# A change to a kernel

A Trainium2 kernel in Tile for eight cores. Each change is traced through the code before it is run; then its result is given, and at the end why.

## The inputs

From the reference program:

~~~python
kernel_name = 'mk_vit_tower_postln_d1_tok_img1024_r4_1ee1a2'
~~~

The reference program's inputs, by name, type and shape, before any split over the cores:

~~~text
x: bfloat16 [64, 3, 96, 96]
L0_tok_W: bfloat16 [256, 768]
L0_tok_b: bfloat16 [256]
L0_tok_cls_token: bfloat16 [1, 1, 256]
L0_tok_pos_enc: bfloat16 [1, 37, 256]
L0_attn_W_in: bfloat16 [1024, 256]
L0_attn_conv_w: bfloat16 [512, 1, 4]
L0_attn_conv_b: bfloat16 [512]
L0_attn_W_x: bfloat16 [33, 512]
L0_attn_W_dt: bfloat16 [512, 1]
L0_attn_b_dt: bfloat16 [512]
L0_attn_A_log: bfloat16 [512, 16]
L0_attn_D_param: bfloat16 [512]
L0_attn_W_out: bfloat16 [256, 512]
L0_ffn_gate_w: bfloat16 [32, 256]
L0_ffn_expert_gate: bfloat16 [32, 128, 256]
L0_ffn_expert_up: bfloat16 [32, 128, 256]
L0_ffn_expert_down: bfloat16 [32, 256, 128]
L0_ffn_shared_gate_w: bfloat16 [128, 256]
L0_ffn_shared_up_w: bfloat16 [128, 256]
L0_ffn_shared_down_w: bfloat16 [256, 128]
~~~

## The kernel

This version passes the check below.

~~~python
import concourse.bass as bass
import concourse.tile as tile
from concourse import mybir
F32 = mybir.dt.float32
F32R = mybir.dt.float32r
BF = mybir.dt.bfloat16
AF = mybir.ActivationFunctionType
OP = mybir.AluOpType
AX = mybir.AxisListType
NB, T = 8, 37
NT = NB * T
D, DI, S = 256, 512, 16
E, I = 32, 128
GROUPS = [(0, 4), (4, 8)]
NG = 4 * T
UNITS = [(0, 3), (3, 3), (6, 2), (8, 3), (11, 3), (14, 2)]
def input_shard_spec():
    return {"x": (("core_a", "core_b", "hbm"), None, None, None)}
def kernel(tc, ins, outs):
    nc = tc.nc
    ins = {k: v[tuple(slice(None) for _ in v.shape)] for k, v in ins.items()}
    out = outs[0][:, :, :]
    P = 128
    ctx = []
    def pool(**kw):
        cm = tc.tile_pool(**kw)
        p = cm.__enter__()
        ctx.append(cm)
        return p
    cst = pool(name="cst", bufs=1)
    drp = pool(name="drp", bufs=1, space=bass.MemoryType.DRAM)
    ps = pool(name="ps", bufs=2, space=bass.MemoryType.PSUM)
    psd = pool(name="psd", bufs=3, space=bass.MemoryType.PSUM)
    psy = pool(name="psy", bufs=2, space=bass.MemoryType.PSUM)
    psa = pool(name="psa", bufs=1, space=bass.MemoryType.PSUM)
    dap = pool(name="dap", bufs=1)
    fs = pool(name="fs", bufs=1)
    frc = tc.tile_pool(name="fr", bufs=1)
    fr = frc.__enter__()
    tags = {id(ps): "mm", id(psd): "dbu", id(psy): "y", id(psa): "acc"}
    rot = {"cyc": [ps, psd, psy, psd, ps, psd, psy, psa], "i": 0}
    def psum(shape, dt=F32, p=None):
        if p is None:
            p = rot["cyc"][rot["i"] % len(rot["cyc"])]
            rot["i"] += 1
        full = [128, 512] if dt == F32 else [128, 1024]
        tag = tags[id(p)]
        t = p.tile(full, dt, tag=tag, name=tag)
        n = 1
        for k in shape[1:]:
            n *= k
        v = t[0:shape[0], 0:n]
        if len(shape) == 3:
            v = v.rearrange("p (a b) -> p a b", b=shape[2])
        elif len(shape) == 4:
            v = v.rearrange("p (a b c) -> p a b c", b=shape[2], c=shape[3])
        return v
    mm = nc.tensor.matmul
    man = tc.manual_schedule()
    man.__enter__()
    x = ins["x"]
    idf = cst.tile([P, P], F32, name="idf")
    nc.vector.memset(idf[:], 0.0)
    nc.gpsimd.affine_select(out=idf[:], in_=idf[:], compare_op=OP.not_equal, fill=1.0, base=0,
                            pattern=[[-1, P]], channel_multiplier=1)
    xs = fr.tile([96, 3, 8, 96], BF, name="xs")
    for c in range(3):
        nc.sync.dma_start(out=xs[:, c].rearrange("p i w -> p (i w)"),
                          in_=x[:, c].rearrange("b (r i) w -> b r (i w)", i=8))
    cvr = fr.tile([P, 4, 4], BF, name="cvr")
    alog = fr.tile([P, 4, 16], BF, name="alog")
    wxs = fr.tile([33, 512], BF, name="wxs")
    sm = [fr.tile([P, 4], BF, name="sm%d" % j) for j in range(4)]
    def vec(n):
        a = ins[n]
        return a.rearrange("(k p) o -> p (k o)", p=P) if len(a.shape) == 2 else a.rearrange("(k p) -> p k", p=P)
    posb = fr.tile([97, 256], BF, name="posb")
    nc.vector.memset(posb[:], 0.0)
    with nc.allow_non_contiguous_dma("small per-channel vectors"):
        nc.scalar.dma_start(out=alog[:], in_=ins["L0_attn_A_log"].rearrange("(k p) s -> p k s", p=P))
        nc.gpsimd.dma_start(out=cvr[:], in_=ins["L0_attn_conv_w"].rearrange("(k p) o c -> p k (o c)", p=P))
        nc.gpsimd.dma_start(out=posb[0:37, :], in_=ins["L0_tok_pos_enc"][0])
        nc.gpsimd.dma_start(out=posb[64:65, :], in_=ins["L0_tok_b"].unsqueeze(0))
        nc.gpsimd.dma_start(out=posb[96:97, :], in_=ins["L0_tok_cls_token"][0])
        nc.gpsimd.dma_start(out=wxs[:], in_=ins["L0_attn_W_x"][:, :])
        nc.gpsimd.dma_start(out=sm[0][:], in_=vec("L0_attn_conv_b"))
        nc.gpsimd.dma_start(out=sm[1][:], in_=vec("L0_attn_W_dt"))
        nc.gpsimd.dma_start(out=sm[2][:], in_=vec("L0_attn_b_dt"))
        nc.gpsimd.dma_start(out=sm[3][:], in_=vec("L0_attn_D_param"))
    tokWT = fr.tile([P, 6, 256], BF, name="tokWT")
    winT = fr.tile([P, 2, 1024], BF, name="winT")
    woT = cst.tile([P, 4, 256], BF, name="woT")
    gwT = cst.tile([P, 2, 32], BF, name="gwT")
    nc.sync.dma_start_transpose(out=tokWT[:], in_=ins["L0_tok_W"][:, :])
    nc.sync.dma_start_transpose(out=winT[:], in_=ins["L0_attn_W_in"][:, :])
    nc.sync.dma_start_transpose(out=woT[:], in_=ins["L0_attn_W_out"][:, :])
    nc.sync.dma_start_transpose(out=gwT[:], in_=ins["L0_ffn_gate_w"][:, :])
    wgT = cst.tile([P, 2, 33, 128], BF, name="wgT")
    wuT = cst.tile([P, 2, 33, 128], BF, name="wuT")
    wdT = cst.tile([P, 33, 256], BF, name="wdT")
    EC = 4
    wjobs = []
    for e0 in range(0, E, EC):
        for w, n in ((wgT, "L0_ffn_expert_gate"), (wuT, "L0_ffn_expert_up")):
            wjobs.append((w[:, :, e0:e0 + EC, :].rearrange("p k e i -> p k (e i)"),
                          ins[n][e0:e0 + EC].rearrange("e i d -> (e i) d")))
        wjobs.append((wdT[:, e0:e0 + EC, :].rearrange("p e d -> p (e d)").unsqueeze(1),
                      ins["L0_ffn_expert_down"][e0:e0 + EC].rearrange("e d i -> (e d) i")))
    wjobs.append((wgT[:, :, 32, :], ins["L0_ffn_shared_gate_w"][:, :]))
    wjobs.append((wuT[:, :, 32, :], ins["L0_ffn_shared_up_w"][:, :]))
    wjobs.append((wdT[:, 32:33, :], ins["L0_ffn_shared_down_w"][:, :]))
    def wload(k):
        for _ in range(k):
            o_, i_ = wjobs.pop(0)
            nc.sync.dma_start_transpose(out=o_, in_=i_)
    wload(8)
    nhalf = cst.tile([P, 2], F32, name="nhalf")
    nc.gpsimd.memset(nhalf[:], -0.5)
    zb = fr.tile([P, 512], BF, name="zb")
    nc.vector.memset(zb[:], 0.0)
    pwm = psum([P, 512], F32, psa)
    def warm(n, cols=512):
        for _ in range(n):
            mm(pwm[:, 0:cols], lhsT=zb[:, 0:P], rhs=zb[:, 0:cols], start=True, stop=True, skip_group_check=True)
    warm(7)
    idb = cst.tile([P, P], BF, name="idb")
    nc.vector.tensor_copy(idb[:], idf[:])
    xdh = fr.tile([P, 4, 8, 40], BF, name="xdh")
    xdl = fr.tile([P, 4, 8, 40], BF, name="xdl")
    for t_ in (xdh, xdl):
        nc.vector.memset(t_[:].rearrange("p a b t -> p (a b) t")[:, :, 0:3], 0.0)
    oh = fr.tile([97, 8, 37], BF, name="oh")
    nc.vector.memset(oh[:], 0.0)
    nc.vector.tensor_copy(oh[0:37], idb[0:37, 0:37].unsqueeze(1).to_broadcast([37, 8, 37]))
    nc.vector.memset(oh[64:65, :, 1:37], 1.0)
    nc.vector.memset(oh[96:97, :, 0:1], 1.0)
    wxBC = fr.tile([P, 4, P], BF, name="wxBC")
    nc.vector.memset(wxBC[:], 0.0)
    A = cst.tile([P, 4, 16], F32, name="A")
    nc.scalar.activation(A[:], alog[:], AF.Exp)
    dmy = fr.tile([P, 2], F32, name="dmy")
    dA0 = [dap.tile([P, 1, 8, NG], F32, tag="dS", name="dS", bufs=2) for _ in range(2)]
    dAJ = {(dt, hf): dap.tile([P, 2, 8, NG], F32, tag="dJ", name="dJ", bufs=4) for dt in (1, 2) for hf in range(2)}
    for t_ in dA0 + list(dAJ.values()):
        nc.gpsimd.memset(t_[:].rearrange("p g s n -> p (g s n)").rearrange("p (x t) -> p x t", t=T)[:, :, 0:1], 0.0)
    maskT = fs.tile([111, 37, 16], BF, name="maskT")
    nc.gpsimd.memset(maskT[:], 0.0)
    for k in range(3):
        nc.gpsimd.affine_select(out=maskT[:], in_=maskT[:], compare_op=OP.not_equal, fill=1.0, base=-37 * k,
                                pattern=[[-1, 37], [0, 16]], channel_multiplier=1)
    xT = fr.tile([P, 6, 48, 6], BF, name="xT")
    xr = fr.tile([96, 3, 6, 8, 16], BF, name="xr")
    cv = fr.tile([P, 4, 4], F32, name="cv")
    dconv = fr.tile([P, 16, P], BF, name="dconv")
    for c in range(3):
        nc.vector.tensor_copy(xr[:, c], xs[:, c].rearrange("p i (n j) -> p n i j", j=16))
    nc.vector.tensor_copy(cv[:], cvr[:])
    for c in range(3):
        pt = psum([P, 6, 96], BF)
        for nw in range(6):
            nc.tensor.transpose(pt[:, nw, :], xr[:, c, nw].rearrange("p i j -> p (i j)"), idb[0:96, 0:96])
        src = pt.rearrange("p n (m q) -> p q m n", q=2)
        nc.scalar.copy(xT[:, 2 * c], src[:, 0])
        nc.vector.tensor_copy(xT[:, 2 * c + 1], src[:, 1])
    nc.scalar.activation(dmy[:], idf[:, 0:2], AF.Silu)
    h0h = cst.tile([P, 2, NT], BF, name="h0h")
    h0l = cst.tile([P, 2, NT], BF, name="h0l")
    for k in range(0, 8):
        nc.vector.tensor_scalar(dconv[:, k, :], idb[:], cv[:, k // 4, k % 4:k % 4 + 1], None, op0=OP.mult)
    for m in range(2):
        ph = psum([P, 8, 37])
        mm(ph, lhsT=posb[:, m * 128:(m + 1) * 128], rhs=oh[:], start=True, stop=False)
        for f in range(6):
            mm(ph[:, :, 1:37], lhsT=tokWT[:, f, m * 128:(m + 1) * 128],
               rhs=xT[:, f].rearrange("p (b h) w -> p b (h w)", b=8), start=False, stop=(f == 5))
        phf = ph.rearrange("p b t -> p (b t)")
        nc.scalar.copy(h0h[:, m], phf)
        nc.vector.tensor_tensor(h0l[:, m], phf, h0h[:, m], op=OP.subtract)
    warm(2)
    for k in range(8, 16):
        nc.vector.tensor_scalar(dconv[:, k, :], idb[:], cv[:, k // 4, k % 4:k % 4 + 1], None, op0=OP.mult)
    def inproj(ms, pools=(None,) * 4):
        pf = [psum([P, 8, 37], F32, pools[i]) for i in range(len(ms))]
        for i_, hh in enumerate((h0h, h0l)):
            for k in range(2):
                for p_, m in zip(pf, ms):
                    mm(p_.rearrange("p b t -> p (b t)"), lhsT=winT[:, k, m * 128:(m + 1) * 128], rhs=hh[:, k],
                       start=(i_ == 0 and k == 0), stop=(i_ == 1 and k == 1))
        return pf
    u = fs.tile([P, 4, NT], F32, name="u")
    uh = cst.tile([P, 4, NT], BF, name="uh")
    ul = cst.tile([P, 4, NT], BF, name="ul")
    smf = cst.tile([P, 4, 4], F32, name="smf")
    pwx = psum([P, 4, 34], BF)
    for k in range(4):
        nc.tensor.transpose(pwx[:, k, 0:33], wxs[:, k * 128:(k + 1) * 128], idb[0:33, 0:33])
    wxT = fr.tile([P, 4, P], BF, name="wxT")
    pxs = inproj([0, 1]) + inproj([2, 3])
    for dt in range(4):
        nc.scalar.copy(xdh[:, dt, :, 3:40], pxs[dt])
        nc.vector.tensor_tensor(xdl[:, dt, :, 3:40], pxs[dt], xdh[:, dt, :, 3:40], op=OP.subtract)
    nc.vector.tensor_copy(wxT[:], pwx[:, :, 0:1].to_broadcast([P, 4, P]))
    nc.vector.tensor_copy(wxBC[:, :, 0:16], pwx[:, :, 1:17])
    nc.vector.tensor_copy(wxBC[:, :, 32:48], pwx[:, :, 17:33])
    for j in range(4):
        nc.gpsimd.tensor_copy(smf[:, :, j], sm[j][:])
    nc.gpsimd.tensor_scalar(A[:], A[:], -1.0, None, op0=OP.mult)
    pBC = psum([P, NT], F32, psa)
    pdt = psum([P, NT], F32, psy)
    def conv(dt):
        pc = psum([P, 8, 37], F32, (psd, ps)[dt % 2])
        n = 0
        for xx in (xdh, xdl):
            for k in range(4):
                mm(pc, lhsT=dconv[:, dt * 4 + k, :], rhs=xx[:, dt, :, k:k + 37], start=(n == 0), stop=(n == 7))
                n += 1
        nc.scalar.activation(u[:, dt], pc.rearrange("p b t -> p (b t)"), AF.Silu, bias=smf[:, dt, 0:1])
        nc.vector.tensor_copy(uh[:, dt], u[:, dt])
        nc.vector.tensor_tensor(ul[:, dt], u[:, dt], uh[:, dt], op=OP.subtract)
    def xproj(k):
        for i_, uu in enumerate((uh, ul)):
            mm(pBC, lhsT=wxBC[:, k], rhs=uu[:, k], start=(i_ == 0 and k == 0), stop=(i_ == 1 and k == 3))
            mm(pdt, lhsT=wxT[:, k], rhs=uu[:, k], start=(i_ == 0 and k == 0), stop=(i_ == 1 and k == 3))
    conv(0)
    conv(1)
    conv(2)
    xproj(0)
    conv(3)
    xproj(1)
    xproj(2)
    xproj(3)
    nc.scalar.activation(dmy[:], idf[:, 0:2], AF.Softplus)
    CS = fr.tile([48, NT], F32, name="CS")
    BS = fr.tile([16, 8, 3, 37], BF, name="BS")
    pB = pBC[0:16, :].rearrange("p (b t) -> p b t", b=8)
    nc.scalar.copy(CS[32:48, :], pBC[32:48, :])
    nc.vector.tensor_copy(BS[:, :, 0, :], pB)
    nc.vector.tensor_tensor(BS[:, :, 2, :], pB, BS[:, :, 0, :], op=OP.subtract)
    nc.vector.tensor_copy(BS[:, :, 1, :], BS[:, :, 0, :])
    cdr = drp.tile([16, NT], F32, name="cdr")
    nc.sync.dma_start(out=cdr[:, :], in_=CS[32:48, :])
    Cb = cst.tile([P, 16, NT], F32, name="Cb")
    for s0, s1 in ((0, 2), (2, 6), (6, 11), (11, 16)):
        nc.sync.dma_start(out=Cb[:, s0:s1].rearrange("p s n -> p (s n)"),
                          in_=cdr[s0:s1, :].rearrange("s n -> (s n)").partition_broadcast(P))
    wload(len(wjobs))
    delta = cst.tile([P, 4, NT], F32, name="delta")
    for dt in range(4):
        nc.scalar.activation(delta[:, dt], pdt, AF.Softplus, bias=smf[:, dt, 2:3], scale=smf[:, dt, 1:2])
    pBT = psum([111, 8, 16], BF, ps)
    for b in range(8):
        nc.tensor.transpose(pBT[:, b, :], BS[:, b].rearrange("p k t -> p (k t)"), idb[0:16, 0:16])
    BT = fs.tile([111, 8, 16], BF, name="BT")
    bd = cst.tile([111, 8, 37, 16], BF, name="bd")
    def mkbd(eng, b):
        eng.tensor_tensor(bd[:, b], maskT[:], BT[:, b].unsqueeze(1).to_broadcast([111, 37, 16]), op=OP.mult)
    duSs = {}
    duT = cst.tile([111, 4, 8, P], BF, name="duT")
    def du_split(dt, e1, e2, e3):
        du = fs.tile([P, NT], F32, tag="du", name="du", bufs=1)
        d3 = du[:].rearrange("p (b t) -> p b t", b=8)
        duS = duSs[dt] = fs.tile([P, 8, 3, 37], BF, tag="duS", name="duS", bufs=1)
        e1.tensor_tensor(du[:], delta[:, dt], u[:, dt], op=OP.mult)
        e1.tensor_copy(duS[:, :, 0, :], d3)
        e2.tensor_tensor(duS[:, :, 1, :], d3, duS[:, :, 0, :], op=OP.subtract)
        e3.tensor_copy(duS[:, :, 2, :], duS[:, :, 0, :])
    def du_tr(dt, p=None, eng=None):
        pT = psum([111, 8, 128], BF, p)
        for b in range(8):
            nc.tensor.transpose(pT[:, b, :], duSs[dt][:, b].rearrange("p k t -> p (k t)"), idb[:])
        if eng is nc.scalar:
            nc.scalar.copy(duT[:, dt], pT)
        else:
            nc.vector.tensor_copy(duT[:, dt], pT)
    dD = cst.tile([P, 4, P], BF, name="dD")
    for dt in range(4):
        nc.gpsimd.tensor_scalar(dD[:, dt, :], idb[:], smf[:, dt, 3:4], None, op0=OP.mult)
    nc.vector.tensor_copy(BT[:], pBT)
    mkbd(nc.gpsimd, 2)
    mkbd(nc.gpsimd, 3)
    du_split(0, nc.vector, nc.vector, nc.vector)
    mkbd(nc.vector, 0)
    du_tr(0, psd)
    mkbd(nc.vector, 1)
    du_split(1, nc.vector, nc.vector, nc.vector)
    pzs = inproj([4, 5], (ps, ps)) + inproj([6, 7], (psy, psa))
    rot["cyc"] = [ps]
    def expg(dt, hf, g=None):
        d4 = delta[:, dt].rearrange("p (g b t) -> p g b t", g=2, t=T)[:, :, :, 1:37]
        t_ = dA0[hf] if dt == 0 else dAJ[dt, hf]
        v = t_[:].rearrange("p g s (b t) -> p g s b t", t=T)
        for s in range(8):
            sc_ = A[:, dt, hf * 8 + s:hf * 8 + s + 1]
            if dt == 0:
                nc.scalar.activation(v[:, 0, s, :, 1:37], d4[:, g], AF.Exp, scale=sc_)
            else:
                nc.scalar.activation(v[:, :, s, :, 1:37], d4, AF.Exp, scale=sc_)
    def dAv(g, dt, s0, ns):
        hf, so = divmod(s0, 8)
        t_ = dA0[hf][:, 0] if dt == 0 else dAJ[dt, hf][:, g]
        return t_[:, so:so + ns].rearrange("p s n -> p (s n)")
    sz = cst.tile([P, 4, NT], F32, name="sz")
    for hf in range(2):
        expg(0, hf, 0)
        for dt in (2 * hf, 2 * hf + 1):
            nc.scalar.activation(sz[:, dt], pzs[dt].rearrange("p b t -> p (b t)"), AF.Tanh, scale=0.5)
    for dt in (1, 2):
        expg(dt, 0)
        expg(dt, 1)
    yzs = {}
    for g, (b0, b1) in enumerate(GROUPS):
        n = (b1 - b0) * T
        yzs[g] = (cst.tile([P, 4, n], BF, name="yh%d" % g), cst.tile([P, 4, n], BF, name="yl%d" % g))
    units = []
    for g, (b0, b1) in enumerate(GROUPS):
        units += [(g, dt, s0, ns) for dt in range(4) for s0, ns in UNITS]
    N0 = sum(1 for u_ in units if u_[0] == 0)
    N = len(units)
    def scan_all(hooks):
        pds, hcs, pys, pend = {}, {}, {}, []
        def dbu(i):
            g, dt, s0, ns = units[i]
            b0, b1 = GROUPS[g]
            nb = b1 - b0
            pd = psum([P, ns, nb, T], F32, psd)
            for b in range(nb):
                mm(pd[:, :, b, :], lhsT=duT[:, dt, b0 + b], rhs=bd[:, b0 + b, :, s0:s0 + ns].rearrange("p t s -> p s t"),
                   start=True, stop=True)
            pds[i] = pd
        def fold(eng, i):
            hc, k = hcs[i]
            eng.tensor_tensor(hc[:, 0:k // 2], hc[:, 0:k // 2], hc[:, k // 2:k], op=OP.add)
            hcs[i] = (hc, k // 2)
        def ysum(i):
            g, dt, s0, ns = units[i]
            b0, b1 = GROUPS[g]
            n = (b1 - b0) * T
            if s0 == 0:
                py = pys[g, dt] = psum([P, n], F32, psy)
                for i_, uu in enumerate((uh, ul)):
                    mm(py, lhsT=dD[:, dt], rhs=uu[:, dt, b0 * T:b1 * T], start=(i_ == 0), stop=False)
            py = pys[g, dt]
            hc, k = hcs.pop(i)
            last = s0 + ns == S
            for s in range(k):
                mm(py, lhsT=idf[:], rhs=hc[:, s], start=False, stop=(last and s == k - 1))
            if last:
                def fin_():
                    yh, yl = yzs[g]
                    yz = wk.tile([P, n], F32, tag="yz", name="yz", bufs=1)
                    nc.vector.scalar_tensor_tensor(yz[:], py, 0.5, sz[:, dt, b0 * T:b1 * T], op0=OP.mult, op1=OP.mult)
                    nc.vector.tensor_copy(yh[:, dt], yz[:])
                    nc.vector.tensor_tensor(yl[:, dt], yz[:], yh[:, dt], op=OP.subtract)
                pend.append(fin_)
        LAG = 2
        dbu(0)
        dbu(1)
        for i in range(N + LAG + 1):
            if i + 2 < N:
                dbu(i + 2)
            if i < N:
                g, dt, s0, ns = units[i]
                b0, b1 = GROUPS[g]
                n = (b1 - b0) * T
                h = wk.tile([P, 444], F32, tag="h", name="h", bufs=3)
                nc.vector.tensor_tensor_scan(
                    h[:, 0:ns * n], dAv(g, dt, s0, ns),
                    pds.pop(i).rearrange("p s b t -> p (s b t)"), 0.0, op0=OP.mult, op1=OP.add)
                hcf = wk.tile([P, 444], F32, tag="hc", name="hc", bufs=3)
                hc = hcf[:, 0:ns * n].rearrange("p (s n) -> p s n", n=n)
                nc.gpsimd.tensor_tensor(hc, h[:, 0:ns * n].rearrange("p (s n) -> p s n", n=n),
                                        Cb[:, s0:s0 + ns, b0 * T:b1 * T], op=OP.mult)
                hcs[i] = (hc, ns)
            while pend:
                pend.pop(0)()
            if 0 <= i - LAG < N:
                ysum(i - LAG)
            for f in hooks.get(i, ()):
                f()
            yield
    frc.__exit__(None, None, None)
    dap2 = pool(name="dap2", bufs=1, reuse_waits="tile")
    wk = pool(name="wk", bufs=2, reuse_waits="tile")
    for hf in range(2):
        dAJ[3, hf] = t_ = dap2.tile([P, 2, 8, NG], F32, tag="dJ", name="dJ", bufs=2)
        nc.gpsimd.memset(t_[:].rearrange("p g s n -> p (g s n)").rearrange("p (x t) -> p x t", t=T)[:, :, 0:1], 0.0)
    expg(3, 0)
    expg(3, 1)
    def mksz(dt):
        nc.vector.scalar_tensor_tensor(sz[:, dt], sz[:, dt], 1.0, pzs[dt].rearrange("p b t -> p (b t)"),
                                       op0=OP.add, op1=OP.mult)
    def step(gen, k=1):
        for _ in range(k):
            if next(gen, "end") == "end":
                return False
        return True
    V, G = nc.vector, nc.gpsimd
    hooks = {
        1: [lambda: mksz(0), lambda: mksz(1)],
        2: [lambda: du_tr(1, ps)],
        3: [lambda: mksz(2), lambda: mksz(3)],
        6: [lambda: du_split(2, V, V, V)],
        7: [lambda: expg(0, 0, 1), lambda: expg(0, 1, 1)],
        8: [lambda: du_tr(2, ps)],
        9: [lambda: mkbd(G, 4)],
        11: [lambda: du_split(3, V, V, V)],
        13: [lambda: du_tr(3, ps), lambda: mkbd(G, 5)],
        15: [lambda: step(p0)],
        16: [lambda: mkbd(G, 6)],
        19: [lambda: mkbd(G, 7)],
        20: [lambda: step(p0)],
        46: [lambda: step(p1)],
        47: [lambda: step(p1)],
    }
    st, hbl, hbl2, accs, ogs = {}, {}, {}, {}, {}
    def post(g, prot):
        b0, b1 = GROUPS[g]
        n = (b1 - b0) * T
        npair = (b1 - b0) // 2
        yh, yl = yzs[g]
        save = None
        h1 = wk.tile([74, npair, 256], F32, tag="h1", name="h1", bufs=1)
        hb = wk.tile([P, 2, n], BF, tag="hb%d" % g, name="hb", bufs=1)
        hl = wk.tile([P, 2, n], BF, tag="hl%d" % g, name="hl", bufs=1)
        hbl[g] = (hb, hl)
        mv = wk.tile([74, npair, 2], F32, tag="mv", name="mv", bufs=1)
        rs = wk.tile([74, npair], F32, tag="rs", name="rs", bufs=1)
        pA, pB_ = prot
        po2 = psum([74, npair, 256], F32, pA)
        pos = [po2[:, pr] for pr in range(npair)]
        def W(pr, ks):
            c0 = b0 * T + pr * 74
            po = pos[pr]
            if 0 in ks:
                for k in range(2):
                    for hh in (h0h, h0l):
                        mm(po[:, k * 128:(k + 1) * 128], lhsT=hh[:, k, c0:c0 + 74], rhs=idb[:],
                           start=(pr != 1 and k == 0 and hh is h0h), stop=False, skip_group_check=True)
            for k in ks:
                for yy in (yh, yl):
                    mm(po, lhsT=yy[:, k, pr * 74:(pr + 1) * 74], rhs=woT[:, k], start=False,
                       stop=(k == 3 and yy is yl), skip_group_check=True)
        for pr in range(npair):
            W(pr, (0, 1))
        yield
        for pr in range(npair):
            W(pr, (2,))
        yield
        for pr in range(npair):
            W(pr, (3,))
        pts = psum([P, npair, 2, 74], F32, pB_)
        yield
        for pr in range(npair):
            bs = wk.tile([74, 6], F32, tag="bs", name="bs")
            nc.vector.bn_stats(bs[:], pos[pr])
            nc.vector.bn_aggr(mv[:, pr], bs[:])
        nc.vector.tensor_scalar(mv[:, :, 1], mv[:, :, 1], 1e-5, None, op0=OP.add)
        nc.vector.tensor_scalar(mv[:, :, 0], mv[:, :, 0], -1.0, None, op0=OP.mult)
        yield
        nc.gpsimd.tensor_tensor(rs[:], mv[:, :, 1], nhalf[0:74, 0:1].to_broadcast([74, npair]), op=OP.pow)
        nc.gpsimd.tensor_tensor(mv[:, :, 0], mv[:, :, 0], rs[:], op=OP.mult)
        yield
        for pr in range(npair):
            nc.scalar.activation(h1[:, pr], pos[pr], AF.Identity, bias=mv[:, pr, 0:1], scale=rs[:, pr:pr + 1])
        yield
        for pr in range(npair):
            for k in range(2):
                nc.tensor.transpose(pts[:, pr, k, :], h1[:, pr, k * 128:(k + 1) * 128], idf[0:74, 0:74])
        yield
        hv = [t_[:].rearrange("p k (r t) -> p r k t", r=npair) for t_ in (hb, hl)]
        nc.scalar.copy(hv[0], pts)
        nc.vector.tensor_tensor(hv[1], pts, hv[0], op=OP.subtract)
        hbl2[g] = True
        yield
        pl = psum([74, npair, 32], F32, pB_)
        for pr in range(npair):
            sl = slice(pr * 74, (pr + 1) * 74)
            for k in range(2):
                for i_, hh in enumerate((hb, hl)):
                    mm(pl[:, pr], lhsT=hh[:, k, sl], rhs=gwT[:, k], start=(k == 0 and i_ == 0), stop=(k == 1 and i_ == 1))
        yield
        lg = wk.tile([74, npair, 32], F32, tag="lg", name="lg", bufs=1)
        sc = wk.tile([74, npair, 32], F32, tag="sc", name="sc", bufs=1)
        nc.vector.tensor_scalar(lg[:], pl, 1e-30, None, op0=OP.add)
        nc.scalar.activation(sc[:], lg[:], AF.Silu)
        rl = wk.tile([74, npair, 32], F32, tag="rl", name="rl", bufs=1)
        nc.vector.reciprocal(rl[:], lg[:])
        yield
        nc.vector.tensor_tensor(sc[:], sc[:], rl[:], op=OP.mult)
        gs = wk.tile([74, npair, 8], F32, tag="gs", name="gs", bufs=1)
        nc.vector.tensor_reduce(gs[:], sc[:].rearrange("p r (g e) -> p r g e", e=4), axis=AX.X, op=OP.add)
        g8 = wk.tile([74, npair, 8], F32, tag="g8", name="g8", bufs=1)
        gm = wk.tile([74, npair, 8], F32, tag="gm", name="gm", bufs=1)
        for pr in range(npair):
            nc.vector.max(g8[:, pr], gs[:, pr])
        yield
        nc.vector.tensor_tensor(gm[:], gs[:], g8[:, :, 3:4].to_broadcast([74, npair, 8]), op=OP.is_ge)
        ms = wk.tile([74, npair, 32], F32, tag="ms", name="ms", bufs=1)
        nc.vector.tensor_tensor(ms[:].rearrange("p r (g e) -> p r g e", e=4), sc[:].rearrange("p r (g e) -> p r g e", e=4),
                                gm[:].unsqueeze(3).to_broadcast([74, npair, 8, 4]), op=OP.mult)
        t8 = wk.tile([74, npair, 8], F32, tag="t8", name="t8", bufs=1)
        rp = wk.tile([74, npair, 32], F32, tag="rp", name="rp", bufs=1)
        for pr in range(npair):
            nc.vector.max(t8[:, pr], ms[:, pr])
        yield
        sw = wk.tile([74, npair], F32, tag="sw", name="sw", bufs=1)
        nc.vector.tensor_reduce(sw[:], t8[:], axis=AX.X, op=OP.add)
        for pr in range(npair):
            nc.vector.match_replace(rp[:, pr], t8[:, pr], ms[:, pr], 0.0)
        nc.vector.tensor_scalar(sw[:], sw[:], 1e-12, None, op0=OP.max)
        nc.vector.tensor_tensor(ms[:], ms[:], rp[:], op=OP.subtract)
        nc.vector.reciprocal(sw[:], sw[:])
        yield
        cb = wk.tile([74, npair, 32], BF, tag="cb", name="cb", bufs=1)
        nc.vector.tensor_tensor(cb[:], ms[:], sw[:].unsqueeze(2).to_broadcast([74, npair, 32]), op=OP.mult)
        pcT = psum([32, npair, 74], BF, pB_)
        for pr in range(npair):
            nc.tensor.transpose(pcT[:, pr, :], cb[:, pr], idb[0:74, 0:74])
        yield
        cT = wk.tile([32, n], BF, tag="cT", name="cT", bufs=1)
        nc.vector.tensor_copy(cT[:], pcT.rearrange("p r t -> p (r t)"))
        cdw = drp.tile([32, n], BF, name="cdw%d" % g)
        nc.sync.dma_start(out=cdw[:, :], in_=cT[:])
        wbt = dap.tile([P, 32, n], BF, tag="dJ", name="wbt%d" % g, bufs=4)
        for e0 in range(0, 32, 8):
            nc.sync.dma_start(
                out=wbt[:, e0:e0 + 8].rearrange("p e n -> p (e n)"),
                in_=cdw[e0:e0 + 8, :].rearrange("e n -> (e n)").partition_broadcast(P))
        st[g] = (hb, hl, wbt)
        yield
    def moe_units(g):
        b0, b1 = GROUPS[g]
        n = (b1 - b0) * T
        step = 512 // n
        hb, hl = hbl[g]
        def nextp():
            c_ = mcyc["pools"]
            mcyc["i"] += 1
            return c_[mcyc["i"] % len(c_)]
        acc = None
        order = [32] + list(range(32))
        units = [order[i:i + step] for i in range(0, 33, step)]
        hus = {}
        def gu(i):
            es = units[i]
            ne = len(es)
            pg = psum([P, ne, n], F32, nextp())
            pu = psum([P, ne, n], F32, nextp())
            for w, pp in ((wgT, pg), (wuT, pu)):
                for i_, e in enumerate(es):
                    for k in range(2):
                        mm(pp[:, i_], lhsT=w[:, k, e], rhs=hb[:, k], start=(k == 0), stop=(k == 1))
            sg = wk.tile([P, step, n], BF, tag="sg", name="sg", bufs=2)
            nc.scalar.activation(sg[:, 0:ne], pg, AF.Silu)
            if i < 10:
                if i == 0:
                    hus["t"] = dap.tile([P, 10, step, n], BF, tag="dJ", name="hu%d" % g, bufs=4)
                hu = hus["t"][:, i]
            else:
                hu = wk.tile([P, step, n], BF, tag="hu", name="hu", bufs=1)[:]
            nc.vector.tensor_tensor(hu[:, 0:ne], pu, sg[:, 0:ne], op=OP.mult)
            hus[i] = hu
        def down(i):
            es = units[i]
            ne = len(es)
            hu = hus.pop(i)
            wbt = st[g][2]
            o = 1 if es[0] == 32 else 0
            nc.vector.tensor_tensor(hu[:, o:ne], hu[:, o:ne], wbt[:, es[o]:es[o] + ne - o], op=OP.mult)
            yield
            for i_, e in enumerate(es):
                for m in range(2):
                    mm(acc[:, m], lhsT=wdT[:, e, m * 128:(m + 1) * 128], rhs=hu[:, i_], start=False,
                       stop=(i == len(units) - 1), skip_group_check=True)
        for i in range(len(units)):
            gu(i)
            yield
        gd[g] = True
        acc = psum([P, 2, n], F32, psa)
        for m in range(2):
            mm(acc[:, m], lhsT=idb[:], rhs=hb[:, m], start=(m == 0), stop=False, skip_group_check=True)
            mm(acc[:, m], lhsT=idb[:], rhs=hl[:, m], start=False, stop=False, skip_group_check=True)
        d = [down(i) for i in range(len(units))]
        next(d[0])
        next(d[1])
        for i in range(len(units)):
            if i + 2 < len(units):
                next(d[i + 2])
            next(d[i], None)
            yield
        accs[g] = acc
    def final(g):
        b0, b1 = GROUPS[g]
        n = (b1 - b0) * T
        npair = (b1 - b0) // 2
        acc = accs[g]
        ao = wk.tile([P, 2, n], F32, tag="ao", name="ao", bufs=1)
        nc.scalar.copy(ao[:, 0], acc[:, 0])
        nc.vector.tensor_copy(ao[:, 1], acc[:, 1])
        yield
        og = wk.tile([74, npair, 256], BF, tag="og%d" % g, name="og", bufs=1)
        mv = wk.tile([74, npair, 2], F32, tag="mv2", name="mv2", bufs=1)
        rs = wk.tile([74, npair], F32, tag="rs2", name="rs2", bufs=1)
        pt2 = psum([74, npair, 256], F32, psy)
        pt = [pt2[:, pr] for pr in range(npair)]
        for pr in range(npair):
            for k in range(2):
                nc.tensor.transpose(pt[pr][:, k * 128:(k + 1) * 128], ao[:, k, pr * 74:(pr + 1) * 74], idf[:])
        yield
        for pr in range(npair):
            bs = wk.tile([74, 6], F32, tag="bs", name="bs")
            nc.vector.bn_stats(bs[:], pt[pr])
            nc.vector.bn_aggr(mv[:, pr], bs[:])
        nc.vector.tensor_scalar(mv[:, :, 1], mv[:, :, 1], 1e-5, None, op0=OP.add)
        nc.gpsimd.tensor_tensor(rs[:], mv[:, :, 1], nhalf[0:74, 0:1].to_broadcast([74, npair]), op=OP.pow)
        yield
        for pr in range(npair):
            nc.vector.tensor_scalar(og[:, pr], pt[pr], mv[:, pr, 0:1], rs[:, pr:pr + 1], op0=OP.subtract, op1=OP.mult)
        yield
        ogs[g] = og
    mcyc = {"pools": [ps], "i": 0}
    gd = {}
    p0, p1 = post(0, (psa, ps)), post(1, (psy, psy))
    m0, m1 = moe_units(0), moe_units(1)
    for i, _ in enumerate(scan_all(hooks)):
        if i >= N0 + 2:
            step(p0)
        if i >= N0 + 12 and i % 2 and 0 in hbl2:
            step(m0)
    mcyc["pools"] = [ps, psd, psd, ps, psd]
    while True:
        a = step(p0)
        b = step(m0)
        c = step(p1)
        d = step(m1) if (1 in hbl2 and 0 in accs) else False
        if not (a or b or c):
            break
    ov = out.rearrange("(r b2 bb) t d -> b2 (bb t) r d", r=8, bb=2)
    ev = [dap2.tile([74, 2, 8, 256], BF, tag="dJ", name="ev%d" % i, bufs=2) for i in range(2)]
    with tc.collective(replica_groups=[list(range(8))], shared_outs=[e[:] for e in ev], sems=2) as cc:
        incs = [0, 0]
        def send(g):
            for pr in range(2):
                incs[g] += cc.remote_dma_broadcast_einops(ev[g][:, pr], ogs[g][:, pr], remote_sem=cc.sems[g],
                                                          repeat="R p f -> S p R f")
        f0 = final(0)
        while step(f0):
            step(m1)
        send(0)
        while step(m1):
            pass
        for _ in final(1):
            pass
        send(1)
        for g in range(2):
            cc.wait_inc(cc.sems[g], incs[g], acquire=[ev[g][:]])
            for pr in range(2):
                (nc.sync, nc.scalar)[pr].dma_start(out=ov[2 * g + pr], in_=ev[g][:, pr])
    man.__exit__(None, None, None)
    for cm in reversed(ctx):
        cm.__exit__(None, None, None)
~~~

## The check

Each version is built for the chip and then run in the instruction-level simulator with its race detector on. The run must end, and the outputs must be finite and agree with the reference within bounds. A version can fail by a data race, a semaphore race, a deadlock, NaN or inf, wrong values, a read of memory that it has not written, or a refusal by the build. The simulator fills memory that was never written with NaN and refuses most reads of bytes that still belong to an earlier tile. Tile gives a tile its slot at its first write; tiles of one tag take their slots in the order in which the code first writes them, while other ready work may be reordered; a deadlock over slots is found when the kernel is built. The race detector takes semaphore waits and drains, with what follows from them, as order. Queue order serves between TensorE's matmuls and transposes, except in the row-tile case below; on another engine it does not order a compute instruction's write after an earlier compute instruction's read, whatever the distance. It also counts as data races, when nothing orders them, two engines on one PSUM bank and 32-partition quadrant, reads included; two matmuls from different row tiles of one tiling mode into one bank and quadrant; and two Pool instructions in which different Q7 cores both read or both write the same 16 partitions, the cores being counted from each operand's start partition. A wait on an engine's compute instruction covers its earlier compute instructions. Most reads of SBUF or PSUM bytes last written under another tensor's name are refused, padding included.

## Change 1, to the kernel above

~~~diff
--- before.py
+++ after.py
@@ -229,6 +229,7 @@
     xproj(1)
     xproj(2)
     xproj(3)
+    pzs = inproj([4, 5], (ps, ps))
     nc.scalar.activation(dmy[:], idf[:, 0:2], AF.Softplus)
     CS = fr.tile([48, NT], F32, name="CS")
     BS = fr.tile([16, 8, 3, 37], BF, name="BS")
@@ -247,9 +248,10 @@
     delta = cst.tile([P, 4, NT], F32, name="delta")
     for dt in range(4):
         nc.scalar.activation(delta[:, dt], pdt, AF.Softplus, bias=smf[:, dt, 2:3], scale=smf[:, dt, 1:2])
-    pBT = psum([111, 8, 16], BF, ps)
+    pBT = psum([111, 8, 16], BF, psd)
     for b in range(8):
         nc.tensor.transpose(pBT[:, b, :], BS[:, b].rearrange("p k t -> p (k t)"), idb[0:16, 0:16])
+    pzs += inproj([6, 7], (psy, psa))
     BT = fs.tile([111, 8, 16], BF, name="BT")
     bd = cst.tile([111, 8, 37, 16], BF, name="bd")
     def mkbd(eng, b):
@@ -276,14 +278,13 @@
     for dt in range(4):
         nc.gpsimd.tensor_scalar(dD[:, dt, :], idb[:], smf[:, dt, 3:4], None, op0=OP.mult)
     nc.vector.tensor_copy(BT[:], pBT)
-    mkbd(nc.gpsimd, 2)
     mkbd(nc.gpsimd, 3)
     du_split(0, nc.vector, nc.vector, nc.vector)
     mkbd(nc.vector, 0)
     du_tr(0, psd)
     mkbd(nc.vector, 1)
+    mkbd(nc.vector, 2)
     du_split(1, nc.vector, nc.vector, nc.vector)
-    pzs = inproj([4, 5], (ps, ps)) + inproj([6, 7], (psy, psa))
     rot["cyc"] = [ps]
     def expg(dt, hf, g=None):
         d4 = delta[:, dt].rearrange("p (g b t) -> p g b t", g=2, t=T)[:, :, :, 1:37]
@@ -291,8 +292,8 @@
         v = t_[:].rearrange("p g s (b t) -> p g s b t", t=T)
         for s in range(8):
             sc_ = A[:, dt, hf * 8 + s:hf * 8 + s + 1]
-            if dt == 0:
-                nc.scalar.activation(v[:, 0, s, :, 1:37], d4[:, g], AF.Exp, scale=sc_)
+            if g is not None:
+                nc.scalar.activation(v[:, 0 if dt == 0 else g, s, :, 1:37], d4[:, g], AF.Exp, scale=sc_)
             else:
                 nc.scalar.activation(v[:, :, s, :, 1:37], d4, AF.Exp, scale=sc_)
     def dAv(g, dt, s0, ns):
@@ -329,8 +330,8 @@
             pds[i] = pd
         def fold(eng, i):
             hc, k = hcs[i]
-            eng.tensor_tensor(hc[:, 0:k // 2], hc[:, 0:k // 2], hc[:, k // 2:k], op=OP.add)
-            hcs[i] = (hc, k // 2)
+            eng.tensor_tensor(hc[:, 0], hc[:, 0], hc[:, k - 1], op=OP.add)
+            hcs[i] = (hc, k - 1)
         def ysum(i):
             g, dt, s0, ns = units[i]
             b0, b1 = GROUPS[g]
@@ -352,7 +353,7 @@
                     nc.vector.tensor_copy(yh[:, dt], yz[:])
                     nc.vector.tensor_tensor(yl[:, dt], yz[:], yh[:, dt], op=OP.subtract)
                 pend.append(fin_)
-        LAG = 2
+        LAG = 3
         dbu(0)
         dbu(1)
         for i in range(N + LAG + 1):
@@ -366,11 +367,13 @@
                 nc.vector.tensor_tensor_scan(
                     h[:, 0:ns * n], dAv(g, dt, s0, ns),
                     pds.pop(i).rearrange("p s b t -> p (s b t)"), 0.0, op0=OP.mult, op1=OP.add)
-                hcf = wk.tile([P, 444], F32, tag="hc", name="hc", bufs=3)
+                hcf = wk.tile([P, 444], F32, tag="hc", name="hc", bufs=4)
                 hc = hcf[:, 0:ns * n].rearrange("p (s n) -> p s n", n=n)
                 nc.gpsimd.tensor_tensor(hc, h[:, 0:ns * n].rearrange("p (s n) -> p s n", n=n),
                                         Cb[:, s0:s0 + ns, b0 * T:b1 * T], op=OP.mult)
                 hcs[i] = (hc, ns)
+                if g == 1 and ns == 3:
+                    fold(nc.gpsimd, i)
             while pend:
                 pend.pop(0)()
             if 0 <= i - LAG < N:
@@ -384,8 +387,8 @@
     for hf in range(2):
         dAJ[3, hf] = t_ = dap2.tile([P, 2, 8, NG], F32, tag="dJ", name="dJ", bufs=2)
         nc.gpsimd.memset(t_[:].rearrange("p g s n -> p (g s n)").rearrange("p (x t) -> p x t", t=T)[:, :, 0:1], 0.0)
-    expg(3, 0)
-    expg(3, 1)
+    expg(3, 0, 0)
+    expg(3, 1, 0)
     def mksz(dt):
         nc.vector.scalar_tensor_tensor(sz[:, dt], sz[:, dt], 1.0, pzs[dt].rearrange("p b t -> p (b t)"),
                                        op0=OP.add, op1=OP.mult)
@@ -400,14 +403,15 @@
         2: [lambda: du_tr(1, ps)],
         3: [lambda: mksz(2), lambda: mksz(3)],
         6: [lambda: du_split(2, V, V, V)],
-        7: [lambda: expg(0, 0, 1), lambda: expg(0, 1, 1)],
+        7: [lambda: expg(0, 0, 1), lambda: expg(0, 1, 1), lambda: expg(3, 0, 1), lambda: expg(3, 1, 1)],
         8: [lambda: du_tr(2, ps)],
-        9: [lambda: mkbd(G, 4)],
+        9: [lambda: mkbd(V, 4)],
+        10: [lambda: mkbd(V, 5)],
         11: [lambda: du_split(3, V, V, V)],
-        13: [lambda: du_tr(3, ps), lambda: mkbd(G, 5)],
+        13: [lambda: du_tr(3, ps)],
         15: [lambda: step(p0)],
-        16: [lambda: mkbd(G, 6)],
-        19: [lambda: mkbd(G, 7)],
+        16: [lambda: mkbd(V, 6)],
+        19: [lambda: mkbd(V, 7)],
         20: [lambda: step(p0)],
         46: [lambda: step(p1)],
         47: [lambda: step(p1)],
@@ -419,7 +423,7 @@
         npair = (b1 - b0) // 2
         yh, yl = yzs[g]
         save = None
-        h1 = wk.tile([74, npair, 256], F32, tag="h1", name="h1", bufs=1)
+        h1 = wk.tile([P, npair, 256], F32, tag="h1", name="h1", bufs=1)[0:74]
         hb = wk.tile([P, 2, n], BF, tag="hb%d" % g, name="hb", bufs=1)
         hl = wk.tile([P, 2, n], BF, tag="hl%d" % g, name="hl", bufs=1)
         hbl[g] = (hb, hl)
@@ -499,7 +503,7 @@
         nc.vector.tensor_tensor(ms[:].rearrange("p r (g e) -> p r g e", e=4), sc[:].rearrange("p r (g e) -> p r g e", e=4),
                                 gm[:].unsqueeze(3).to_broadcast([74, npair, 8, 4]), op=OP.mult)
         t8 = wk.tile([74, npair, 8], F32, tag="t8", name="t8", bufs=1)
-        rp = wk.tile([74, npair, 32], F32, tag="rp", name="rp", bufs=1)
+        rp = wk.tile([74, npair, 32], F32, tag="rl", name="rp", bufs=1)
         for pr in range(npair):
             nc.vector.max(t8[:, pr], ms[:, pr])
         yield
@@ -558,6 +562,7 @@
                 hu = hus["t"][:, i]
             else:
                 hu = wk.tile([P, step, n], BF, tag="hu", name="hu", bufs=1)[:]
+            yield
             nc.vector.tensor_tensor(hu[:, 0:ne], pu, sg[:, 0:ne], op=OP.mult)
             hus[i] = hu
         def down(i):
@@ -573,7 +578,7 @@
                     mm(acc[:, m], lhsT=wdT[:, e, m * 128:(m + 1) * 128], rhs=hu[:, i_], start=False,
                        stop=(i == len(units) - 1), skip_group_check=True)
         for i in range(len(units)):
-            gu(i)
+            yield from gu(i)
             yield
         gd[g] = True
         acc = psum([P, 2, n], F32, psa)
@@ -594,7 +599,7 @@
         n = (b1 - b0) * T
         npair = (b1 - b0) // 2
         acc = accs[g]
-        ao = wk.tile([P, 2, n], F32, tag="ao", name="ao", bufs=1)
+        ao = wk.tile([P, 2, 256], F32, tag="h1", name="ao", bufs=1)[:, :, 0:n]
         nc.scalar.copy(ao[:, 0], acc[:, 0])
         nc.vector.tensor_copy(ao[:, 1], acc[:, 1])
         yield
@@ -623,16 +628,19 @@
     p0, p1 = post(0, (psa, ps)), post(1, (psy, psy))
     m0, m1 = moe_units(0), moe_units(1)
     for i, _ in enumerate(scan_all(hooks)):
-        if i >= N0 + 2:
+        if i >= N0 + 3:
             step(p0)
-        if i >= N0 + 12 and i % 2 and 0 in hbl2:
+        if i >= N0 + 9 and 0 in hbl2:
             step(m0)
     mcyc["pools"] = [ps, psd, psd, ps, psd]
+    n1 = 0
     while True:
         a = step(p0)
-        b = step(m0)
+        b = step(m0, 2)
         c = step(p1)
-        d = step(m1) if (1 in hbl2 and 0 in accs) else False
+        if 1 in hbl2 and 0 in gd and n1 < 14:
+            step(m1)
+            n1 += 1
         if not (a or b or c):
             break
     ov = out.rearrange("(r b2 bb) t d -> b2 (bb t) r d", r=8, bb=2)
~~~

### Trace

1. Hunks in diff order.
 - `pzs = inproj([4, 5], (ps, ps))` moves up after `xproj(3)`: two "mm" banks.
 - `pBT` goes from `ps` to `psd`; `inproj([6, 7], (psy, psa))` follows its transposes.
 - `mkbd` of b=2 goes from GpSimd to Vector; the old `pzs` line is deleted.
 - `expg` gains a per-group form for dt 3.
 - `fold` adds the last block to block 0 and lowers k by one.
 - `LAG` 2 becomes 3; "hc" bufs 3 becomes 4; group 1 units of ns 3 are folded on GpSimd.
 - `expg(3, hf)` is split: group 0 before the scan, group 1 in hook 7.
 - Hooks 9, 10, 13, 16, 19: `mkbd` 4..7 on Vector.
 - `h1` becomes 128 partitions, sliced to 74; `rp` shares tag "rl"; `ao` shares tag "h1".
 - `gu` becomes a generator with a yield before the `hu` write.
 - Driver: p0 from `N0 + 3`, m0 from `N0 + 9` at every i; the tail loop steps m0 twice and m1 up to 14 times.

2. PSUM of the moved projections. The `ps` slots held conv(1) and conv(3), whose only readers are their Silu activations, issued earlier. The new `pzs[0]`, `pzs[1]` take them. Does anything ask for `ps` before they are freed? The next is `du_tr(1, ps)` in hook 2, after `mksz(0)`, `mksz(1)` in hook 1. `pBT` and `du_tr(0, psd)` use psd, three slots. `pzs[3]` takes psa from `pBC`, whose readers (the CS copy and the BS operations) precede it in the text. `pzs[2]` takes the psy slot that `pdt` does not hold. No slot cycle is visible.

3. `mkbd` on Vector. Both inputs, `maskT` and `BT`, start at partition 0, and all operands are in SBUF. `dbu(24)`, the first for group 1, is issued at i=22; `mkbd(V, 7)` is in hook 19. The writes precede the reads.

4. `expg` split. For dt 3, g 0, the write is `v[:, 0, s, :, 1:37]` from `d4[:, 0]`; for g 1, `v[:, 1, ...]`. Column 0 is memset for both groups. Group 0 is read at units 18..23, and group 1 at 42..47, well after hook 7. dt 0 still reuses group slot 0, with its first readers (units 0..5) issued before hook 7. Closed.

5. `fold` with k=3: block 0 becomes block 0 + block 2, k=2, and `ysum` adds blocks 0 and 1. The sum is complete. Both Pool instructions use partitions 0..127, so each Q7 core re-reads only its own sixteen partitions; the dependence is tracked by the language's access history besides.

6. `LAG = 3` against fixed hook numbers. `UNITS` has six entries, so group 0 has dt 0 at units 0..5, dt 1 at 6..11, dt 2 at 12..17 and dt 3 at 18..23, with N0=24. Inside one trip the order is: scan; `while pend: pend.pop(0)()`; `ysum(i - LAG)`; `for f in hooks.get(i, ())`. The gated pair `yh[:, dt]`, `yl[:, dt]` is written only by `fin_`, appended in `ysum` of the last unit of a dt and run in the next trip.
 - First trip that matters, i=3: `ysum(0)`, allocating `py`.
 - dt 1: `ysum(11)` at i=14, `fin_` at i=15 before the hooks. Hook 15 runs `step(p0)`, emitting `W(pr, (0, 1))`, which reads `yh[:, 0]` and `yh[:, 1]`. Both are written, with nothing to spare.
 - dt 2: `ysum(17)` runs at i=20, and appends `fin_` after the pend loop of that trip has passed. Its `fin_` runs at i=21.
 - Hook 20 still runs `step(p0)`.

7. What does the second step of p0 emit? After the first yield: `W(pr, (2,))`, whose matmuls are `lhsT=yy[:, k, pr * 74:(pr + 1) * 74]` for `yy in (yh, yl)`, k=2. So at i=20 TensorE is given a read of `yh[:, 2]` and `yl[:, 2]` for group 0, before the trip-21 instructions that first write them. Could an unprinted order save it? Dependences come from the order in which code issues accesses; the later Vector write becomes a write after this read, so it waits for the matmul rather than feeding it. Does another line write those bytes earlier? `yzs[g]` are made by `cst.tile(...)` with their own names, with no memset; only `fin_` writes them, at index dt. Dt 0 and dt 1 cover indices 0 and 1 alone. Under the previous LAG of 2, `ysum(17)` fell at 19 and `fin_` at 20, ahead of the hook, which shows why the hook number had been sufficient. Now index 2 is unwritten when it is read, on every schedule.

8. Do the other W calls hold? Step 3 of p0 is at i=27: `ysum(23)` at 26, `fin_` at 27 before the yield, so `W(pr, (3,))` is covered by the changed `N0 + 3`. For group 1, hook 46 needs unit 35 (`fin_` at 39) and hook 47 needs unit 41 (`fin_` at 45); unit 47 finishes at i=51, the last trip of `range(52)`. Only hook 20 is short.

9. "hc" with four buffers: unit i's tile is read by `ysum` at i+3, and the slot is requested again at i+4. Enough.

10. Tag "dJ" in dap. p0 reaches its eighth step at i=32, setting `hbl2[0]`. At i=33 m0 issues unit 0's gate and up matmuls; the `hu` write follows at i=34. dt 1, hf 0 of group 1 is last read by unit 32, so a slot is free. `wbt0` is written at i=39, after dt 1, hf 1's last reader at unit 35. Four later tiles meet four slots.

11. Shared tags. `rl` is last read by `sc * rl`, before `rp` is written by `match_replace`. `ao` needs [128, 2, 256] fp32, the same size as the widened `h1`, whose readers are the p0 and p1 transposes, long issued before `final`. Both names write what they read.

12. Weighing. The restructured slots, folds and shared tags all close. The one fault is hook 20: TensorE consumes `yh`/`yl` index 2 of group 0 one trip before its first write. It is certain, not schedule dependent. The bytes were never written and hold the simulator's NaN fill, which would also flow through `po2` into the normalisation; the forecast is that the read of unwritten memory is the first failure.

Verdict before the run: it reads memory that it has not written, or goes out of bounds (chance of passing: 4 in 100).

### Result

The version read memory that it had not written, or went out of bounds.

~~~text
concourse.bass_interp.WorkerFailure: Worker process crashed during simulation: 1 (exit code 1), 2 (exit code 1), 3 (exit code 1), 4 (exit code 1), 5 (exit code 1), 6 (exit code 1), 7 (exit code 1), 8 (exit code 1)
Worker 1 raised RuntimeError: Attempt to read data for sbuf tensor yh0_563 (id: 63) accessed memory that's uninitialized
(The other workers' errors are in this exception's `raised`, and on stderr.)
~~~

## Trying a fix

Steps 6 and 7 of the trace already found this: the refused tensor `yh0_563` is group 0's `yh`, whose index 2 is first written at trip 21 under `LAG = 3`, while hook 20 reads it. The second step of p0 has to follow that `fin_`, so its hook moves to 21.

~~~diff
--- before.py
+++ after.py
@@ -413,5 +413,5 @@
         16: [lambda: mkbd(V, 6)],
         19: [lambda: mkbd(V, 7)],
-        20: [lambda: step(p0)],
+        21: [lambda: step(p0)],
         46: [lambda: step(p1)],
         47: [lambda: step(p1)],
~~~

At trip 21 the pend loop runs the dt 2 `fin_` before the hooks, so both `yh` and `yl` have index 2. Hook 15, trip 27 and hooks 46 and 47 keep their order after their writers. No tile or byte is added, and p0's third step stays at 27. The remaining risk is a fault that the early crash hid in the earlier start of m0 or in the shared tags; recounting their slots finds none. Chance of passing: 90 in 100.

The patched version passed the check.

The pass confirms that p0's second step, issued at trip 21, comes after the dt 2 `fin_`, and that no second fault lay behind the first in the check. It does not prove each slot or tag hunk alone, and the patched version was not run on a chip. The patch cures the fault. It issues `W(pr, (2,))` one trip later than change 1 did; hooks 15, 46 and 47 already come after their `fin_` and need no move.

## Why change 1 failed

Tile takes the dependences between accesses of a tile from the order in which the code issues them, so a write issued later cannot feed a read issued earlier, and the check refuses this matmul's read of memory that was never written. Before the change, `LAG = 2` put the dt 2 `fin_` in trip 20 itself, ahead of that trip's hooks.

A chip would be harmed (not run): by the code the output projection would take stale SBUF bytes in place of the gated values.

The trace in hindsight. The forecast was right, by the right cause. Steps 6 and 7 decided it, and the pass of the patched version bears them out.

One slip is in step 1: "Hooks 9, 10, 13, 16, 19: `mkbd` 4..7 on Vector". The four calls are in hooks 9, 10, 16 and 19; hook 13 only loses its `mkbd(G, 5)`.

The other counts recompute: 39, 45 and 51 in step 8, and 32, 34 and 39 in step 10. The trace named no second fault. The patched version keeps the slot, fold and tag changes closed in steps 2 to 5 and 9 to 11, and its pass agrees with those closings as a whole.

To carry over. When a change lengthens a software-pipeline lag, recompute the trip of each delayed write, including any deferral to the next trip, and compare it with every consumer pinned to a fixed trip number.
